# A change to a kernel

A Trainium2 kernel in raw Bass. Each change is traced through the code before it is run; then its result is given, and at the end why.

## The inputs

The reference program's inputs, by name, type and shape:

~~~text
dense_ctx: float32 [2048, 16]
ids: int32 [2048, 40]
tbl_0: float32 [1000, 32]
tbl_1: float32 [1250, 32]
tbl_2: float32 [1000, 32]
tbl_3: float32 [12500, 32]
tbl_4: float32 [1000, 32]
tbl_5: float32 [125000, 32]
tbl_6: float32 [12500, 32]
tbl_7: float32 [1000, 32]
tbl_8: float32 [1000, 32]
tbl_9: float32 [12500, 32]
tbl_10: float32 [12500, 32]
tbl_11: float32 [1000, 32]
tbl_12: float32 [125000, 32]
tbl_13: float32 [1000, 32]
tbl_14: float32 [125000, 32]
tbl_15: float32 [1250, 32]
tbl_16: float32 [125000, 32]
tbl_17: float32 [1250, 32]
tbl_18: float32 [1000, 32]
tbl_19: float32 [1250, 32]
tbl_20: float32 [1000, 32]
tbl_21: float32 [125000, 32]
tbl_22: float32 [125000, 32]
tbl_23: float32 [1000, 32]
tbl_24: float32 [12500, 32]
tbl_25: float32 [125000, 32]
tbl_26: float32 [1000, 32]
tbl_27: float32 [12500, 32]
tbl_28: float32 [1250, 32]
tbl_29: float32 [12500, 32]
tbl_30: float32 [1250, 32]
tbl_31: float32 [1000, 32]
tbl_32: float32 [1000, 32]
tbl_33: float32 [1000, 32]
tbl_34: float32 [1000, 32]
tbl_35: float32 [1250, 32]
tbl_36: float32 [1000, 32]
tbl_37: float32 [1250, 32]
tbl_38: float32 [1000, 32]
tbl_39: float32 [1250, 32]
W_top1: float32 [796, 512]
b_top1: float32 [512]
W_top2: float32 [512, 256]
b_top2: float32 [256]
W_top3: float32 [256, 1]
L0_rec_W: float32 [780, 32, 32]
~~~

## The kernel

This version passes the check below.

~~~python
from contextlib import ExitStack
import numpy as np
import concourse.bass as bass
from concourse import mybir
F32 = mybir.dt.float32
BF16 = mybir.dt.bfloat16
I32 = mybir.dt.int32
I16 = mybir.dt.int16
ACT = mybir.ActivationFunctionType
ALU = mybir.AluOpType
PART = 128
BATCH, FIELDS, EMB, DENSE = 2048, 40, 32, 16
HID1, HID2 = 512, 256
CHUNK = 512
CHUNKS = BATCH // CHUNK
Q = PART // EMB
GROUPS = FIELDS // Q
GATHERS = CHUNK // EMB
PAIRS = FIELDS * (FIELDS - 1) // 2
QUADS = GROUPS * (GROUPS + 1) // 2
TOTAL = CHUNKS * QUADS
PER_KT = EMB // Q
KT = -(-QUADS // PER_KT)
DENSE_ROW = Q * (PER_KT - 1)
M1, M2 = HID1 // PART, HID2 // PART
ROW_SLOTS, ET_SLOTS, PROD_SLOTS = 6, 13, 3
PAIR_BANKS = 3
TRANSPOSE_AHEAD = 2
SUMS_BEHIND = 2
LOADS = [(0, 3), (3, 10), (10, 21), (21, 36), (36, QUADS)]
SPLITS = [(0, 0), (1, 0), (0, 1), (1, 1), (2, 0), (2, 1)]
ROUNDS = [(0, 0), (1, 0), (0, 1), (1, 1), (2, 0), (2, 1)]
LAYERS = [(KT, M1), (M1, M2), (M2, 1)]
MLP_OUTS = M1 + M2 + 1
MLP_STEPS = [(layer_, m_, k_) for layer_, (ins_, outs_) in enumerate(LAYERS)
             for m_ in range(outs_) for k_ in range(ins_)]
def mlp_out(layer, m):
    return sum(outs for _, outs in LAYERS[:layer]) + m
HOT_ROWS = 1000
HOT_FIELDS = [0, 2, 4, 7, 8, 11, 13, 18, 20, 23, 26, 31]
PERM = HOT_FIELDS + [f for f in range(FIELDS) if f not in HOT_FIELDS]
HOT_GROUPS = len(HOT_FIELDS) // Q
HOT_COUNT = (3, 3, 2, 3)
HOTS = [(t, g) for t in range(CHUNKS) for g in range(HOT_COUNT[t])]
GATHERED = [(t, g) for t in range(CHUNKS) for g in range(HOT_COUNT[t], GROUPS)]
UNITS, PARTS_OF = 8, 3
HOT_SLOTS = 4
def quad(n):
    g = max(g for g in range(GROUPS) if g * (g + 1) // 2 <= n)
    return g, n - g * (g + 1) // 2
def quad_of(g, c):
    return g * (g + 1) // 2 + c
def plan_sides():
    sides = {(t, n): [] for t in range(CHUNKS) for n in range(QUADS)}
    for u in range(UNITS):
        sides[0, u // 3].append(("hot", 2, u))
    for t in range(CHUNKS):
        mlp = [("mlp",) + step for step in MLP_STEPS] if t > 0 else []
        ahead = [[("hot", h, u) for u in range(UNITS)] for h, (t_, _) in enumerate(HOTS) if t_ == t + 1]
        first = LAYERS[0][0] * LAYERS[0][1]
        work = mlp[:first] + sum(ahead[:1], []) + mlp[first:] + sum(ahead[1:], [])
        costs = [SIDE_COST[item[0]] for item in work]
        a, b = SIDE_QUADS[t > 0]
        done = 0
        for n in range(a, b, SIDE_STEP):
            share = sum(costs) * min(1.0, (n + SIDE_STEP - a) / (b - a))
            while done < len(work) and (sum(costs[:done + 1]) <= share + 1e-6 or n + SIDE_STEP >= b):
                sides[t, n].append(work[done])
                done += 1
        assert done == len(work)
    return sides
SIDE_COST = {"mlp": 0.9, "hot": 0.7}
SIDE_QUADS = [(12, 54), (3, 53)]
SIDE_STEP = 2
SIDES = plan_sides()
def use_of(t, item):
    return ("hot", item[1]) if item[0] == "hot" else ("mlp", t - 1, mlp_out(item[1], item[2]))
USES = [("hot", 0), ("hot", 1)]
for (t_, n_), items_ in sorted(SIDES.items()):
    for item_ in items_:
        if use_of(t_, item_) not in USES:
            USES.append(use_of(t_, item_))
USE_BEFORE = dict(zip(USES[1:], USES))
FIRST_UNIT = {item[1]: at for at, items in SIDES.items() for item in items if item[0] == "hot" and item[2] == 0}
SHORTENED_AT = {(t, max(0, n - 5)): h for h, (t, n) in FIRST_UNIT.items() if h > 2}
assert len(SHORTENED_AT) == len(HOTS) - 3
def wait(engine, semaphore, count):
    if count > 0:
        engine.wait_ge(semaphore, count)
def hots_until(t, g):
    return sum(h <= (t, g) for h in HOTS)
def gathered_until(t, g):
    return sum(h <= (t, g) for h in GATHERED)
def rows_of(g, c):
    return range(Q) if c < g else range(1, Q)
def first_of_sum(kt, r):
    return next(n for n in range(kt * PER_KT, QUADS) if r in rows_of(*quad(n)))
def last_of_sum(kt, r):
    return [n for n in range(kt * PER_KT, min((kt + 1) * PER_KT, QUADS)) if r in rows_of(*quad(n))][-1]
def build(nc, ids, bases, table, hot_ids, hot_table, dense, wt, w1, b1, w2, b2, w3, out):
    ctx = ExitStack()
    with ctx:
        def sb(name, shape, dt=F32):
            return ctx.enter_context(nc.sbuf_tensor(name, shape, dt))
        def sem(name):
            return ctx.enter_context(nc.semaphore(name))
        weights = sb("weights", [PART, QUADS, PART])
        rows = sb("rows", [PART, ROW_SLOTS, CHUNK])
        eT = sb("eT", [PART, ET_SLOTS, CHUNK])
        prods = sb("prods", [PART, PROD_SLOTS, Q, CHUNK])
        zs = sb("zs", [PART, 2, KT, CHUNK])
        h1s = sb("h1s", [PART, M1, CHUNK])
        h2s = sb("h2s", [PART, M2, CHUNK])
        y_row = sb("y_row", [1, CHUNK])
        w1s = sb("w1s", [PART, KT, HID1])
        w2s = sb("w2s", [PART, M1, HID2])
        w3s = sb("w3s", [PART, M2])
        b1s = sb("b1s", [PART, M1])
        b2s = sb("b2s", [PART, M2])
        idx = sb("idx", [PART, GROUPS, CHUNKS, GATHERS], I32)
        base = sb("base", [PART, GROUPS], I32)
        dense_s = sb("dense_s", [DENSE, CHUNK])
        ids32 = sb("ids32", [PART, Q, CHUNK], I32)
        ids16 = sb("ids16", [PART, 2, Q, CHUNK], I16)
        code = sb("code", [PART, UNITS], I32)
        hot = sb("hot", [PART, HOT_SLOTS, Q, CHUNK], BF16)
        parts = sb("parts", [PART, HOT_GROUPS, PARTS_OF, Q * UNITS * EMB], BF16)
        select = sb("select", [PART, EMB + DENSE_ROW])
        place = sb("place", [DENSE, Q, EMB])
        tps = ctx.enter_context(nc.psum_tensor("tps", [PART, PAIR_BANKS, 2, CHUNK], F32))
        zps = ctx.enter_context(nc.psum_tensor("zps", [PART, CHUNK], F32))
        mlp_ps = ctx.enter_context(nc.psum_tensor("mlp_ps", [PART, CHUNK], F32))
        spare = zs[:, :, :, :].rearrange("p a k c -> p (a k c)")
        group_cols = Q * UNITS * EMB
        raw_parts = [spare[:, g * group_cols:(g + 1) * group_cols] for g in range(HOT_GROUPS)]
        spare_ids = spare[:, HOT_GROUPS * group_cols:HOT_GROUPS * group_cols + Q * CHUNK].bitcast(I32)
        wide_ids = [spare_ids if h == 1 else ids32[:, :, :].rearrange("p q c -> p (q c)") for h in range(len(HOTS))]
        between_banks = [mlp_ps[:, :]] * MLP_OUTS
        last_banks = [mlp_ps[:, :]] + [tps[:, at // 2, at % 2, :] for at in range(MLP_OUTS - 1)]
        ids_loaded = sem("ids_loaded")
        ids_based = sem("ids_based")
        rows_gathered = [sem(f"rows_gathered{s}") for s in range(ROW_SLOTS)]
        w_loaded = [sem(f"w_loaded{s}") for s in range(len(LOADS))]
        hot_ids_loaded = [sem(f"hot_ids_loaded{s}") for s in range(2)]
        hot_table_loaded = [sem(f"hot_table_loaded{g}") for g in range(HOT_GROUPS)]
        ids_short = sem("ids_short")
        rounded = sem("rounded")
        remainder = sem("remainder")
        hot_made = sem("hot_made")
        hot_used = sem("hot_used")
        hot_drained = sem("hot_drained")
        code_built = sem("code_built")
        consts_built = sem("consts_built")
        place_built = sem("place_built")
        mlp_loaded = sem("mlp_loaded")
        dense_loaded = sem("dense_loaded")
        transposed = sem("transposed")
        t_filled = sem("t_filled")
        multiplied = sem("multiplied")
        reduced = sem("reduced")
        z_drained = sem("z_drained")
        mlp_filled = sem("mlp_filled")
        mlp_drained = sem("mlp_drained")
        y_stored = sem("y_stored")
        gather_order = list(dict.fromkeys(g for _, g in GATHERED))
        def based_at(g):
            return gather_order.index(g) + 1
        def slot_free(engine, k):
            if k >= ET_SLOTS:
                t, g = divmod(k - ET_SLOTS, GROUPS)
                engine.wait_ge(multiplied, 2 * (t * QUADS + quad_of(GROUPS - 1, g) + 1))
        def group_there(engine, t, g):
            if g < HOT_COUNT[t]:
                engine.wait_ge(hot_drained, hots_until(t, g))
            else:
                engine.wait_ge(transposed, gathered_until(t, g))
        block = ctx.enter_context(nc.Block())
        @block.sync
        def _(sp):
            def load_ids(h):
                t, g = HOTS[h]
                src = hot_ids[g, t].partition_broadcast(PART)
                sp.dma_start(wide_ids[h], src).then_inc(hot_ids_loaded[h % 2], 16)
            def load_dense(t):
                wait(sp, reduced, (t - 1) * QUADS + PER_KT * (KT - 1) + 1)
                sp.dma_start(dense_s[:, :], dense[:, t * CHUNK:(t + 1) * CHUNK]).then_inc(dense_loaded, 16)
            sp.dma_start(idx[:], ids).then_inc(ids_loaded, 16)
            sp.dma_start(base[:], bases).then_inc(ids_loaded, 16)
            load_ids(0)
            sp.dma_start(raw_parts[0], hot_table[:, 0]).then_inc(hot_table_loaded[0], 16)
            load_ids(1)
            for g in range(1, HOT_GROUPS):
                sp.dma_start(raw_parts[g], hot_table[:, g]).then_inc(hot_table_loaded[g], 16)
            for t in range(CHUNKS):
                load_dense(t)
                for h in range(2, len(HOTS)):
                    if max(0, HOTS[h][0] - 1) == t:
                        sp.wait_ge(ids_short, h if h > 2 else 1)
                        load_ids(h)
        @block.gpsimd
        def _(pool):
            pool.iota(code[:, :], pattern=[[1, UNITS]], base=0, channel_multiplier=UNITS).then_inc(code_built, 1)
            pool.memset(place[:, :, :], 0.0).then_inc(place_built, 1)
            pool.wait_ge(place_built, 1)
            pool.affine_select(out=place[:, :, DENSE_ROW:], in_=place[:, :, DENSE_ROW:], compare_op=ALU.not_equal,
                               fill=1.0, base=0, pattern=[[-Q, Q], [-1, Q]],
                               channel_multiplier=1).then_inc(place_built, 1)
            for k, (t, g) in enumerate(GATHERED):
                wait(pool, ids_based, based_at(g))
                wait(pool, transposed, k - ROW_SLOTS + 1)
                for m in range(GATHERS):
                    pool.indirect_dma_start(
                        rows[:, k % ROW_SLOTS, m * EMB:(m + 1) * EMB], None, table,
                        bass.IndirectOffsetOnAxis(ap=idx[:, g, t, m:m + 1], axis=0),
                    ).then_inc(rows_gathered[k % ROW_SLOTS], 16)
        @block.scalar
        def _(act):
            def split_at(g, part):
                return SPLITS.index((g, part)) + 1
            def drain_z(t, kt):
                act.wait_ge(reduced, t * QUADS + min((kt + 1) * PER_KT, QUADS))
                act.activation(zs[:, t % 2, kt, :], zps[:, :], ACT.Copy).then_inc(z_drained, 1)
            def drain_mlp(t, banks, layer, m):
                out_tile = mlp_out(layer, m)
                act.wait_ge(mlp_filled, t * MLP_OUTS + out_tile + 1)
                if layer < 2:
                    dst, bias = [(h1s, b1s), (h2s, b2s)][layer]
                    act.activation(dst[:, m, :], banks[out_tile], ACT.Relu,
                                   bias=bias[:, m:m + 1]).then_inc(mlp_drained, 1)
                else:
                    wait(act, y_stored, t * 16)
                    act.activation(y_row[:, :], banks[out_tile][0:1, :], ACT.Copy).then_inc(mlp_drained, 1)
                    act.wait_ge(mlp_drained, t * MLP_OUTS + MLP_OUTS)
                    act.dma_start(out[0:1, t * CHUNK:(t + 1) * CHUNK], y_row[:, :]).then_inc(y_stored, 16)
            def shorten(h):
                act.wait_ge(hot_ids_loaded[h % 2], 16 * (h // 2 + 1))
                wait(act, hot_made, (h - 1) * UNITS)
                act.activation(ids16[:, h % 2].rearrange("p q c -> p (q c)"), wide_ids[h],
                               ACT.Copy).then_inc(ids_short, 1)
            def round_part(g, part):
                if part == 0:
                    act.wait_ge(hot_table_loaded[g], 16)
                else:
                    act.wait_ge(remainder, split_at(g, part - 1))
                act.activation(parts[:, g, part, :], raw_parts[g], ACT.Copy).then_inc(rounded, 1)
            def drain_hot(h):
                t, g = HOTS[h]
                act.wait_ge(hot_used, (h + 1) * UNITS)
                slot_free(act, t * GROUPS + g)
                act.activation(eT[:, (t * GROUPS + g) % ET_SLOTS, :], mlp_ps[:, :], ACT.Copy).then_inc(hot_drained, 1)
            def load_weights(a, b):
                for (from_, to), loaded in list(zip(LOADS, w_loaded))[a:b]:
                    act.dma_start(weights[:, from_:to, :], wt[:, from_:to, :]).then_inc(loaded, 16)
            load_weights(0, 1)
            shorten(0)
            round_part(0, 0)
            load_weights(1, 2)
            shorten(1)
            round_part(1, 0)
            round_part(0, 1)
            load_weights(2, len(LOADS))
            round_part(1, 1)
            round_part(2, 0)
            round_part(2, 1)
            for dst, src in ((w1s, w1), (w2s, w2), (w3s, w3), (b1s, b1), (b2s, b2)):
                act.dma_start(dst[:], src).then_inc(mlp_loaded, 16)
            drain_hot(0)
            shorten(2)
            drain_hot(1)
            act.wait_ge(remainder, HOT_GROUPS * (PARTS_OF - 1))
            for at in range(TOTAL):
                t, n = divmod(at, QUADS)
                if (t, n) in SHORTENED_AT:
                    shorten(SHORTENED_AT[t, n])
                if at == QUADS:
                    act.wait_ge(mlp_loaded, 16 * 5)
                summed = at - SUMS_BEHIND
                if summed >= 0 and (summed % QUADS == QUADS - 1 or summed % QUADS % PER_KT == PER_KT - 1):
                    drain_z(summed // QUADS, summed % QUADS // PER_KT)
                for kind, *step in SIDES[t, n]:
                    if kind == "hot":
                        h, u = step
                        if u == UNITS - 1:
                            drain_hot(h)
                    else:
                        layer, m, k = step
                        if k == LAYERS[layer][0] - 1:
                            drain_mlp(t - 1, between_banks, layer, m)
            drain_z(CHUNKS - 1, KT - 1)
            for layer, (_, outs) in enumerate(LAYERS):
                for m in range(outs):
                    drain_mlp(CHUNKS - 1, last_banks, layer, m)
            act.wait_ge(y_stored, 16 * CHUNKS)
        @block.vector
        def _(dve):
            def rest(g, part):
                dve.wait_ge(rounded, ROUNDS.index((g, part)) + 1)
                if part == 1:
                    dve.wait_ge(remainder, SPLITS.index((g, 0)) + 1)
                dst = raw_parts[g] if part == 0 else parts[:, g, 2, :]
                dve.tensor_tensor(dst, raw_parts[g], parts[:, g, part, :], ALU.subtract).then_inc(remainder, 1)
            def make_unit(h, u):
                if u == 0:
                    dve.wait_ge(ids_short, h + 1)
                    if h == 0:
                        dve.wait_ge(code_built, 1)
                wait(dve, hot_used, h * UNITS + u - HOT_SLOTS + 1)
                dve.tensor_scalar(hot[:, (h * UNITS + u) % HOT_SLOTS], ids16[:, h % 2], code[:, u:u + 1], None,
                                  ALU.is_equal).then_inc(hot_made, 1)
            def make_units_of(at):
                for kind, *step in SIDES[divmod(at, QUADS)]:
                    if kind == "hot":
                        make_unit(*step)
            def transpose(k):
                t, g = GATHERED[k]
                dve.wait_ge(rows_gathered[k % ROW_SLOTS], (k // ROW_SLOTS + 1) * (16 * GATHERS))
                slot_free(dve, t * GROUPS + g)
                dve.transpose(eT[:, (t * GROUPS + g) % ET_SLOTS, :], rows[:, k % ROW_SLOTS, :]).then_inc(transposed, 1)
            dve.wait_ge(ids_loaded, 32)
            for g in gather_order:
                group = idx[:, g].rearrange("p t m -> p (t m)")
                dve.tensor_tensor(group, group, base[:, g:g + 1].to_broadcast([PART, CHUNKS * GATHERS]),
                                  ALU.add).then_inc(ids_based, 1)
            dve.memset(select[:, :], 0.0).then_inc(consts_built, 1)
            dve.wait_ge(consts_built, 1)
            for q in range(Q):
                dve.memset(select[EMB * q:EMB * (q + 1), DENSE_ROW + q:DENSE_ROW + q + 1],
                           1.0).then_inc(consts_built, 1)
            rest(0, 0)
            for u in range(2):
                make_unit(0, u)
            rest(1, 0)
            rest(0, 1)
            for u in range(2, UNITS):
                make_unit(0, u)
            rest(1, 1)
            for u in range(UNITS):
                make_unit(1, u)
                if u == 3:
                    rest(2, 0)
            rest(2, 1)
            make_units_of(0)
            done = 0
            for at in range(TOTAL):
                t, n = divmod(at, QUADS)
                g, c = quad(n)
                ahead = min(at + TRANSPOSE_AHEAD, TOTAL - 1)
                ahead = (ahead // QUADS, quad(ahead % QUADS)[0])
                while done < len(GATHERED) and GATHERED[done] <= ahead:
                    transpose(done)
                    done += 1
                if c == 0:
                    group_there(dve, t, g)
                wait(dve, reduced, at - PROD_SLOTS + 1)
                for half in range(2):
                    there = [r for r in rows_of(g, c) if r // 2 == half]
                    pair = (2 * at + half) % PAIR_BANKS
                    dve.wait_ge(t_filled, 2 * at + half + 1)
                    dve.tensor_tensor(prods[:, at % PROD_SLOTS, there[0]:there[-1] + 1, :],
                                      tps[:, pair, there[0] % 2:there[-1] % 2 + 1, :],
                                      eT[:, (t * GROUPS + c) % ET_SLOTS, :].unsqueeze(1).to_broadcast(
                                          [PART, len(there), CHUNK]),
                                      ALU.mult).then_inc(multiplied, 1)
                if at + 1 < TOTAL:
                    make_units_of(at + 1)
        @block.tensor
        def _(pe):
            def transform(at):
                t, n = divmod(at, QUADS)
                g, c = quad(n)
                if t == 0 and n in [a for a, _ in LOADS]:
                    pe.wait_ge(w_loaded[[a for a, _ in LOADS].index(n)], 16)
                if c == 0:
                    group_there(pe, t, g)
                wait(pe, multiplied, 2 * at - 1)
                for half in range(2):
                    for r in [r for r in rows_of(g, c) if r // 2 == half]:
                        part = slice(EMB * r, EMB * (r + 1))
                        last = pe.matmul(tps[:, (2 * at + half) % PAIR_BANKS, r % 2, :], weights[part, n, :],
                                         eT[part, (t * GROUPS + g) % ET_SLOTS, :], start=True, stop=True)
                    last.then_inc(t_filled, 1)
            def add_dense(t):
                pe.wait_ge(dense_loaded, 16 * (t + 1))
                if t == 0:
                    pe.wait_ge(place_built, 2)
                for r in range(Q):
                    pe.matmul(zps[EMB * r:EMB * (r + 1), :], place[:, r, :],
                              dense_s[:, :], start=True, stop=False)
            def reduce(at):
                t, n = divmod(at, QUADS)
                kt, slot = divmod(n, PER_KT)
                if slot == 0:
                    wait(pe, z_drained, t * KT + kt)
                    if kt == KT - 1:
                        add_dense(t)
                pe.wait_ge(multiplied, 2 * at + 2)
                for r in rows_of(*quad(n)):
                    off = DENSE_ROW - Q * slot
                    last = pe.matmul(zps[EMB * r:EMB * (r + 1), :], select[:, off:off + EMB],
                                     prods[:, at % PROD_SLOTS, r, :],
                                     start=kt < KT - 1 and n == first_of_sum(kt, r), stop=n == last_of_sum(kt, r))
                last.then_inc(reduced, 1)
            def bank_free(use):
                kind, *before = USE_BEFORE[use]
                if kind == "hot":
                    pe.wait_ge(hot_drained, before[0] + 1)
                else:
                    pe.wait_ge(mlp_drained, before[0] * MLP_OUTS + before[1] + 1)
            def look_up(h, u):
                t, g = HOTS[h]
                at = h * UNITS + u
                if u == 0 and h > 0:
                    bank_free(("hot", h))
                pe.wait_ge(hot_made, at + 1)
                for part in range(PARTS_OF):
                    if t == 0 and u == 0:
                        if part < 2:
                            pe.wait_ge(rounded, ROUNDS.index((g, part)) + 1)
                        else:
                            pe.wait_ge(remainder, SPLITS.index((g, 1)) + 1)
                    for q in range(Q):
                        col = (q * UNITS + u) * EMB
                        last = pe.matmul(mlp_ps[EMB * q:EMB * (q + 1), :], parts[:, g, part, col:col + EMB],
                                         hot[:, at % HOT_SLOTS, q, :], start=u == 0 and part == 0,
                                         stop=u == UNITS - 1 and part == PARTS_OF - 1)
                last.then_inc(hot_used, 1)
            def mlp(t, banks, layer, m, k):
                out_tile = mlp_out(layer, m)
                if k == 0 and banks is between_banks:
                    bank_free(("mlp", t, out_tile))
                if m == 0 and layer > 0:
                    pe.wait_ge(mlp_drained, t * MLP_OUTS + mlp_out(layer - 1, k) + 1)
                if layer == 0 and m == 0:
                    pe.wait_ge(z_drained, t * KT + k + 1)
                w = [w1s, w2s][layer][:, k, m * PART:(m + 1) * PART] if layer < 2 else w3s[:, k:k + 1]
                x = [zs[:, t % 2, k, :], h1s[:, k % M1, :], h2s[:, k % M2, :]][layer]
                dst = banks[out_tile] if layer < 2 else banks[out_tile][0:1, :]
                end = k == LAYERS[layer][0] - 1
                last = pe.matmul(dst, w, x, start=k == 0, stop=end)
                if end:
                    last.then_inc(mlp_filled, 1)
            for h in range(2):
                for u in range(UNITS):
                    look_up(h, u)
            pe.wait_ge(consts_built, 1 + Q)
            for at in range(TOTAL):
                t, n = divmod(at, QUADS)
                transform(at)
                if at >= SUMS_BEHIND:
                    reduce(at - SUMS_BEHIND)
                if at == QUADS:
                    pe.wait_ge(mlp_loaded, 16 * 5)
                for kind, *step in SIDES[t, n]:
                    if kind == "hot":
                        look_up(*step)
                    else:
                        mlp(t - 1, between_banks, *step)
            for at in range(TOTAL - SUMS_BEHIND, TOTAL):
                reduce(at)
            wait(pe, mlp_drained, (CHUNKS - 1) * MLP_OUTS)
            for layer, (ins, outs) in enumerate(LAYERS):
                for k in range(ins):
                    for m in range(outs):
                        mlp(CHUNKS - 1, last_banks, layer, m, k)
def kernel(**inputs):
    import concourse.bacc as bacc
    from concourse.bass_utils import run_bass_kernel_spmd
    x = {name: np.asarray(a) for name, a in inputs.items()}
    ids = x["ids"][:, PERM].reshape(CHUNKS, GATHERS, EMB, GROUPS, Q).transpose(4, 2, 3, 0, 1)
    ids = ids.reshape(PART, GROUPS, CHUNKS, GATHERS)
    tables = [x[f"tbl_{f}"] for f in range(FIELDS)]
    first = np.cumsum([0] + [len(a) for a in tables[:-1]], dtype=np.int32)
    bases = np.repeat(first[PERM].reshape(GROUPS, Q).T, EMB, axis=0)
    hot_ids = x["ids"][:, HOT_FIELDS].reshape(CHUNKS, CHUNK, HOT_GROUPS, Q).transpose(2, 0, 3, 1)
    hot_table = np.zeros((HOT_GROUPS, Q, PART * UNITS, EMB), tables[0].dtype)
    for at, f in enumerate(HOT_FIELDS):
        hot_table[at // Q, at % Q, :HOT_ROWS] = tables[f]
    hot_table = hot_table.reshape(HOT_GROUPS, Q, PART, UNITS * EMB).transpose(2, 0, 1, 3)
    number = {}
    for a in range(FIELDS):
        for b in range(a + 1, FIELDS):
            number[a, b] = len(number)
    w = x["L0_rec_W"]
    wt = np.zeros((Q, EMB, QUADS, Q, EMB), w.dtype)
    w1 = np.zeros((KT, PART, HID1), x["W_top1"].dtype)
    for n in range(QUADS):
        g, c = quad(n)
        for r in range(Q):
            for q in range(Q if c < g else r):
                a, b = PERM[c * Q + q], PERM[g * Q + r]
                k = number[min(a, b), max(a, b)]
                wt[r, :, n, q, :] = w[k].T if a < b else w[k]
                w1[n // PER_KT, EMB * r + Q * (n % PER_KT) + q] = x["W_top1"][k]
    for d in range(DENSE):
        w1[KT - 1, EMB * (d // Q) + DENSE_ROW + d % Q] = x["W_top1"][PAIRS + d]
    arrays = {
        "ids": ids,
        "bases": bases,
        "table": np.concatenate(tables),
        "hot_ids": hot_ids.reshape(HOT_GROUPS, CHUNKS, Q * CHUNK),
        "hot_table": hot_table.reshape(PART, HOT_GROUPS, Q * UNITS * EMB),
        "dense": x["dense_ctx"].T,
        "wt": wt.reshape(PART, QUADS, PART),
        "w1": w1.transpose(1, 0, 2),
        "b1": x["b_top1"].reshape(M1, PART).T,
        "w2": x["W_top2"].reshape(M1, PART, HID2).transpose(1, 0, 2),
        "b2": x["b_top2"].reshape(M2, PART).T,
        "w3": x["W_top3"].reshape(M2, PART).T,
    }
    arrays = {f"in_{name}": np.ascontiguousarray(a) for name, a in arrays.items()}
    nc = bacc.Bacc("TRN2", target_bir_lowering=False, num_devices=1)
    aps = {name: nc.dram_tensor(name, a.shape, mybir.dt.from_np(a.dtype), kind="ExternalInput").ap()
           for name, a in arrays.items()}
    out = nc.dram_tensor("out_y", (BATCH, 1), F32, kind="ExternalOutput").ap()
    build(nc, aps["in_ids"], aps["in_bases"], aps["in_table"], aps["in_hot_ids"],
          aps["in_hot_table"], aps["in_dense"], aps["in_wt"],
          aps["in_w1"], aps["in_b1"], aps["in_w2"], aps["in_b2"], aps["in_w3"], out.rearrange("b o -> o b"))
    r = run_bass_kernel_spmd(nc, [arrays], core_ids=[0])
    return r.results[0]["out_y"]
~~~

## The check

Each version is built for the chip and then run in the instruction-level simulator with its race detector on. The run must end, and the outputs must be finite and agree with the reference within bounds. A version can fail by a data race, a semaphore race, a deadlock, NaN or inf, wrong values, a read of memory that it has not written, or a refusal by the build. The simulator fills memory that was never written with NaN and refuses most reads of bytes that still belong to an earlier tile. The race detector takes semaphore waits and drains, with what follows from them, as order. Queue order serves between TensorE's matmuls and transposes, except in the row-tile case below; on another engine it does not order a compute instruction's write after an earlier compute instruction's read, whatever the distance. It also counts as data races, when nothing orders them, two engines on one PSUM bank and 32-partition quadrant, reads included; two matmuls from different row tiles of one tiling mode into one bank and quadrant; and two Pool instructions in which different Q7 cores both read or both write the same 16 partitions, the cores being counted from each operand's start partition. A wait on an engine's compute instruction covers its earlier compute instructions. Most reads of SBUF or PSUM bytes last written under another tensor's name are refused, padding included.

## Change 1, to the kernel above

~~~diff
--- before.py
+++ after.py
@@ -17,19 +17,52 @@
 GROUPS = FIELDS // Q
 GATHERS = CHUNK // EMB
 PAIRS = FIELDS * (FIELDS - 1) // 2
-QUADS = GROUPS * (GROUPS + 1) // 2
-TOTAL = CHUNKS * QUADS
 PER_KT = EMB // Q
-KT = -(-QUADS // PER_KT)
 DENSE_ROW = Q * (PER_KT - 1)
 M1, M2 = HID1 // PART, HID2 // PART
+def plan_quads():
+    def inside(g, rs):
+        others = [q for q in range(Q) if q not in rs]
+        return [(r, (g, g, tuple(sorted(rs[at + 1:] + others)))) for at, r in enumerate(rs)]
+    def packed(a, b, c, d):
+        a, b, c, d = inside(a, [0, 1, 2]), inside(b, [3, 0, 1]), inside(c, [2, 3, 0]), inside(d, [1, 2, 3])
+        return [dict(a + b[:1]), dict(b[1:] + c[:2]), dict(c[2:] + d)]
+    quads = []
+    for g in range(1, GROUPS):
+        quads += [{r: (g, c, tuple(range(Q))) for r in range(Q)} for c in range(g)]
+        if g == 1:
+            a, b = inside(0, [0, 1, 2]), inside(1, [2, 3, 0])
+            quads += [dict(a[:2] + b[:2]), dict(a[2:] + b[2:])]
+        elif (g - 1) % Q == 0:
+            quads += packed(*range(g - Q + 1, g + 1))
+    return quads
+QUAD = plan_quads()
+QUADS = len(QUAD)
+TOTAL = CHUNKS * QUADS
+KT = -(-QUADS // PER_KT)
+assert QUADS % PER_KT < PER_KT and sum(len(qs) for quad in QUAD for _, _, qs in quad.values()) == PAIRS
+def groups_of(n):
+    return {g for entry in QUAD[n].values() for g in entry[:2]}
+def first_quad(g):
+    return next(n for n in range(QUADS) if g in groups_of(n))
+def last_quad(g):
+    return [n for n in range(QUADS) if g in groups_of(n)][-1]
+def halves_of(n):
+    halves = []
+    for half in range(2):
+        there = [(r, QUAD[n][r][1]) for r in (2 * half, 2 * half + 1) if r in QUAD[n]]
+        if len(there) == 2 and there[0][1] == there[1][1]:
+            halves.append([(there[0][1], there[0][0], there[1][0])])
+        else:
+            halves.append([(c, r, r) for r, c in there])
+    assert all(halves)
+    return halves
 ROW_SLOTS, ET_SLOTS, PROD_SLOTS = 6, 13, 3
 PAIR_BANKS = 3
 TRANSPOSE_AHEAD = 2
-SUMS_BEHIND = 2
 LOADS = [(0, 3), (3, 10), (10, 21), (21, 36), (36, QUADS)]
-SPLITS = [(0, 0), (1, 0), (0, 1), (1, 1), (2, 0), (2, 1)]
-ROUNDS = [(0, 0), (1, 0), (0, 1), (1, 1), (2, 0), (2, 1)]
+SPLITS = [(0, 0), (0, 1), (1, 0), (1, 1), (2, 0), (2, 1)]
+ROUNDS = [(0, 0), (0, 1), (1, 0), (1, 1), (2, 0), (2, 1)]
 LAYERS = [(KT, M1), (M1, M2), (M2, 1)]
 MLP_OUTS = M1 + M2 + 1
 MLP_STEPS = [(layer_, m_, k_) for layer_, (ins_, outs_) in enumerate(LAYERS)
@@ -40,50 +73,52 @@
 HOT_FIELDS = [0, 2, 4, 7, 8, 11, 13, 18, 20, 23, 26, 31]
 PERM = HOT_FIELDS + [f for f in range(FIELDS) if f not in HOT_FIELDS]
 HOT_GROUPS = len(HOT_FIELDS) // Q
-HOT_COUNT = (3, 3, 2, 3)
+HOT_COUNT = (3, 3, 2, 2)
 HOTS = [(t, g) for t in range(CHUNKS) for g in range(HOT_COUNT[t])]
 GATHERED = [(t, g) for t in range(CHUNKS) for g in range(HOT_COUNT[t], GROUPS)]
 UNITS, PARTS_OF = 8, 3
 HOT_SLOTS = 4
-def quad(n):
-    g = max(g for g in range(GROUPS) if g * (g + 1) // 2 <= n)
-    return g, n - g * (g + 1) // 2
-def quad_of(g, c):
-    return g * (g + 1) // 2 + c
+def batches(steps):
+    tiles = {}
+    for step in steps:
+        tiles.setdefault(step[1:4], []).append(step)
+    cut = []
+    for tile in tiles.values():
+        starts = list(range(0, len(tile) - 1, 2))
+        cut += [tile[a:b] for a, b in zip(starts, starts[1:] + [len(tile)])]
+    return cut
 def plan_sides():
-    sides = {(t, n): [] for t in range(CHUNKS) for n in range(QUADS)}
+    sides = {at: [] for at in range(0, TOTAL, 2)}
     for u in range(UNITS):
-        sides[0, u // 3].append(("hot", 2, u))
+        sides[u // (UNITS // 2) * 2].append(("hot", 2, u))
     for t in range(CHUNKS):
-        mlp = [("mlp",) + step for step in MLP_STEPS] if t > 0 else []
-        ahead = [[("hot", h, u) for u in range(UNITS)] for h, (t_, _) in enumerate(HOTS) if t_ == t + 1]
+        mlp = [("mlp", t - 1) + step for step in MLP_STEPS] if t > 0 else []
+        ahead = [[[("hot", h, u)] for u in range(UNITS)] for h, (t_, _) in enumerate(HOTS) if t_ == t + 1]
         first = LAYERS[0][0] * LAYERS[0][1]
-        work = mlp[:first] + sum(ahead[:1], []) + mlp[first:] + sum(ahead[1:], [])
-        costs = [SIDE_COST[item[0]] for item in work]
-        a, b = SIDE_QUADS[t > 0]
+        work = batches(mlp[:first]) + sum(ahead[:1], []) + batches(mlp[first:]) + sum(ahead[1:], [])
+        costs = [sum(SIDE_COST[item[0]] for item in block) for block in work]
+        a, b = (t * QUADS + n for n in SIDE_QUADS[t > 0])
+        cycles = [at for at in sides if a <= at < b]
         done = 0
-        for n in range(a, b, SIDE_STEP):
-            share = sum(costs) * min(1.0, (n + SIDE_STEP - a) / (b - a))
-            while done < len(work) and (sum(costs[:done + 1]) <= share + 1e-6 or n + SIDE_STEP >= b):
-                sides[t, n].append(work[done])
+        for cycle, at in enumerate(cycles):
+            share = sum(costs) * (cycle + 1) / len(cycles)
+            while done < len(work) and sum(costs[:done]) + costs[done] / 2 <= share:
+                if sides[at] and work[done][0][0] == "mlp":
+                    break
+                sides[at] += work[done]
                 done += 1
         assert done == len(work)
     return sides
-SIDE_COST = {"mlp": 0.9, "hot": 0.7}
-SIDE_QUADS = [(12, 54), (3, 53)]
-SIDE_STEP = 2
+SIDE_COST = {"mlp": 0.9, "hot": 0.82}
+SIDE_QUADS = [(8, QUADS - 1), (3, QUADS - 1)]
 SIDES = plan_sides()
-def use_of(t, item):
-    return ("hot", item[1]) if item[0] == "hot" else ("mlp", t - 1, mlp_out(item[1], item[2]))
-USES = [("hot", 0), ("hot", 1)]
-for (t_, n_), items_ in sorted(SIDES.items()):
-    for item_ in items_:
-        if use_of(t_, item_) not in USES:
-            USES.append(use_of(t_, item_))
+def use_of(item):
+    return ("hot", item[1]) if item[0] == "hot" else ("mlp", item[1], mlp_out(item[2], item[3]))
+USES = list(dict.fromkeys([("hot", 0), ("hot", 1)] + [use_of(item) for at in SIDES for item in SIDES[at]]))
 USE_BEFORE = dict(zip(USES[1:], USES))
 FIRST_UNIT = {item[1]: at for at, items in SIDES.items() for item in items if item[0] == "hot" and item[2] == 0}
-SHORTENED_AT = {(t, max(0, n - 5)): h for h, (t, n) in FIRST_UNIT.items() if h > 2}
-assert len(SHORTENED_AT) == len(HOTS) - 3
+SHORTENED_AT = {at - 4: h for h, at in FIRST_UNIT.items() if h > 2}
+assert len(SHORTENED_AT) == len(HOTS) - 3 and min(SHORTENED_AT) >= 0
 def wait(engine, semaphore, count):
     if count > 0:
         engine.wait_ge(semaphore, count)
@@ -91,12 +126,10 @@
     return sum(h <= (t, g) for h in HOTS)
 def gathered_until(t, g):
     return sum(h <= (t, g) for h in GATHERED)
-def rows_of(g, c):
-    return range(Q) if c < g else range(1, Q)
 def first_of_sum(kt, r):
-    return next(n for n in range(kt * PER_KT, QUADS) if r in rows_of(*quad(n)))
+    return next(n for n in range(kt * PER_KT, QUADS) if r in QUAD[n])
 def last_of_sum(kt, r):
-    return [n for n in range(kt * PER_KT, min((kt + 1) * PER_KT, QUADS)) if r in rows_of(*quad(n))][-1]
+    return [n for n in range(kt * PER_KT, min((kt + 1) * PER_KT, QUADS)) if r in QUAD[n]][-1]
 def build(nc, ids, bases, table, hot_ids, hot_table, dense, wt, w1, b1, w2, b2, w3, out):
     ctx = ExitStack()
     with ctx:
@@ -168,12 +201,13 @@
         def slot_free(engine, k):
             if k >= ET_SLOTS:
                 t, g = divmod(k - ET_SLOTS, GROUPS)
-                engine.wait_ge(multiplied, 2 * (t * QUADS + quad_of(GROUPS - 1, g) + 1))
-        def group_there(engine, t, g):
-            if g < HOT_COUNT[t]:
-                engine.wait_ge(hot_drained, hots_until(t, g))
-            else:
-                engine.wait_ge(transposed, gathered_until(t, g))
+                engine.wait_ge(multiplied, 2 * (t * QUADS + last_quad(g) + 1))
+        def groups_there(engine, t, n):
+            for g in sorted(groups_of(n)):
+                if first_quad(g) == n and g < HOT_COUNT[t]:
+                    engine.wait_ge(hot_drained, hots_until(t, g))
+                elif first_quad(g) == n:
+                    engine.wait_ge(transposed, gathered_until(t, g))
         block = ctx.enter_context(nc.Block())
         @block.sync
         def _(sp):
@@ -184,19 +218,31 @@
             def load_dense(t):
                 wait(sp, reduced, (t - 1) * QUADS + PER_KT * (KT - 1) + 1)
                 sp.dma_start(dense_s[:, :], dense[:, t * CHUNK:(t + 1) * CHUNK]).then_inc(dense_loaded, 16)
+            def load_weights(a, b):
+                for (from_, to), loaded in list(zip(LOADS, w_loaded))[a:b]:
+                    sp.dma_start(weights[:, from_:to, :], wt[:, from_:to, :]).then_inc(loaded, 16)
+            def load_table(g):
+                sp.dma_start(raw_parts[g], hot_table[:, g]).then_inc(hot_table_loaded[g], 16)
             sp.dma_start(idx[:], ids).then_inc(ids_loaded, 16)
             sp.dma_start(base[:], bases).then_inc(ids_loaded, 16)
+            load_table(0)
             load_ids(0)
-            sp.dma_start(raw_parts[0], hot_table[:, 0]).then_inc(hot_table_loaded[0], 16)
+            load_table(1)
             load_ids(1)
-            for g in range(1, HOT_GROUPS):
-                sp.dma_start(raw_parts[g], hot_table[:, g]).then_inc(hot_table_loaded[g], 16)
+            load_weights(0, 1)
+            load_table(2)
+            load_weights(1, 2)
             for t in range(CHUNKS):
-                load_dense(t)
                 for h in range(2, len(HOTS)):
                     if max(0, HOTS[h][0] - 1) == t:
-                        sp.wait_ge(ids_short, h if h > 2 else 1)
+                        if h == 2:
+                            sp.wait_ge(hot_made, UNITS)
+                        else:
+                            sp.wait_ge(ids_short, h)
                         load_ids(h)
+                    if h == 2 and t == 0:
+                        load_weights(2, len(LOADS))
+                load_dense(t)
         @block.gpsimd
         def _(pool):
             pool.iota(code[:, :], pattern=[[1, UNITS]], base=0, channel_multiplier=UNITS).then_inc(code_built, 1)
@@ -248,44 +294,38 @@
                 act.wait_ge(hot_used, (h + 1) * UNITS)
                 slot_free(act, t * GROUPS + g)
                 act.activation(eT[:, (t * GROUPS + g) % ET_SLOTS, :], mlp_ps[:, :], ACT.Copy).then_inc(hot_drained, 1)
-            def load_weights(a, b):
-                for (from_, to), loaded in list(zip(LOADS, w_loaded))[a:b]:
-                    act.dma_start(weights[:, from_:to, :], wt[:, from_:to, :]).then_inc(loaded, 16)
-            load_weights(0, 1)
+            round_part(0, 0)
+            round_part(0, 1)
             shorten(0)
-            round_part(0, 0)
-            load_weights(1, 2)
+            round_part(1, 0)
             shorten(1)
-            round_part(1, 0)
-            round_part(0, 1)
-            load_weights(2, len(LOADS))
             round_part(1, 1)
-            round_part(2, 0)
-            round_part(2, 1)
             for dst, src in ((w1s, w1), (w2s, w2), (w3s, w3), (b1s, b1), (b2s, b2)):
                 act.dma_start(dst[:], src).then_inc(mlp_loaded, 16)
             drain_hot(0)
+            round_part(2, 0)
             shorten(2)
             drain_hot(1)
+            round_part(2, 1)
             act.wait_ge(remainder, HOT_GROUPS * (PARTS_OF - 1))
-            for at in range(TOTAL):
-                t, n = divmod(at, QUADS)
-                if (t, n) in SHORTENED_AT:
-                    shorten(SHORTENED_AT[t, n])
-                if at == QUADS:
+            for at in range(0, TOTAL, 2):
+                if at in SHORTENED_AT:
+                    shorten(SHORTENED_AT[at])
+                if at == QUADS // 2 * 2:
                     act.wait_ge(mlp_loaded, 16 * 5)
-                summed = at - SUMS_BEHIND
-                if summed >= 0 and (summed % QUADS == QUADS - 1 or summed % QUADS % PER_KT == PER_KT - 1):
-                    drain_z(summed // QUADS, summed % QUADS // PER_KT)
-                for kind, *step in SIDES[t, n]:
+                for kind, *step in SIDES[at]:
+                    if kind == "mlp":
+                        t, layer, m, k = step
+                        if k == LAYERS[layer][0] - 1:
+                            drain_mlp(t, between_banks, layer, m)
+                for summed in (at - 1, at):
+                    if summed >= 0 and (summed % QUADS == QUADS - 1 or summed % QUADS % PER_KT == PER_KT - 1):
+                        drain_z(summed // QUADS, summed % QUADS // PER_KT)
+                for kind, *step in SIDES[at]:
                     if kind == "hot":
                         h, u = step
                         if u == UNITS - 1:
                             drain_hot(h)
-                    else:
-                        layer, m, k = step
-                        if k == LAYERS[layer][0] - 1:
-                            drain_mlp(t - 1, between_banks, layer, m)
             drain_z(CHUNKS - 1, KT - 1)
             for layer, (_, outs) in enumerate(LAYERS):
                 for m in range(outs):
@@ -300,15 +340,17 @@
                 dst = raw_parts[g] if part == 0 else parts[:, g, 2, :]
                 dve.tensor_tensor(dst, raw_parts[g], parts[:, g, part, :], ALU.subtract).then_inc(remainder, 1)
             def make_unit(h, u):
-                if u == 0:
+                short = h > 0 or u >= 2
+                if h == 0 and u == 0:
+                    dve.wait_ge(hot_ids_loaded[0], 16)
+                    dve.wait_ge(code_built, 1)
+                elif u == (2 if h == 0 else 0):
                     dve.wait_ge(ids_short, h + 1)
-                    if h == 0:
-                        dve.wait_ge(code_built, 1)
                 wait(dve, hot_used, h * UNITS + u - HOT_SLOTS + 1)
-                dve.tensor_scalar(hot[:, (h * UNITS + u) % HOT_SLOTS], ids16[:, h % 2], code[:, u:u + 1], None,
-                                  ALU.is_equal).then_inc(hot_made, 1)
+                dve.tensor_scalar(hot[:, (h * UNITS + u) % HOT_SLOTS], ids16[:, h % 2] if short else ids32[:, :, :],
+                                  code[:, u:u + 1], None, ALU.is_equal).then_inc(hot_made, 1)
             def make_units_of(at):
-                for kind, *step in SIDES[divmod(at, QUADS)]:
+                for kind, *step in SIDES[at]:
                     if kind == "hot":
                         make_unit(*step)
             def transpose(k):
@@ -329,55 +371,54 @@
             rest(0, 0)
             for u in range(2):
                 make_unit(0, u)
-            rest(1, 0)
             rest(0, 1)
             for u in range(2, UNITS):
                 make_unit(0, u)
+                if u == 4:
+                    rest(1, 0)
             rest(1, 1)
             for u in range(UNITS):
                 make_unit(1, u)
-                if u == 3:
-                    rest(2, 0)
+            rest(2, 0)
             rest(2, 1)
             make_units_of(0)
             done = 0
             for at in range(TOTAL):
                 t, n = divmod(at, QUADS)
-                g, c = quad(n)
                 ahead = min(at + TRANSPOSE_AHEAD, TOTAL - 1)
-                ahead = (ahead // QUADS, quad(ahead % QUADS)[0])
+                ahead = (ahead // QUADS, max(max(groups_of(n)) for n in range(ahead % QUADS + 1)))
                 while done < len(GATHERED) and GATHERED[done] <= ahead:
                     transpose(done)
                     done += 1
-                if c == 0:
-                    group_there(dve, t, g)
+                groups_there(dve, t, n)
                 wait(dve, reduced, at - PROD_SLOTS + 1)
-                for half in range(2):
-                    there = [r for r in rows_of(g, c) if r // 2 == half]
+                for half, banks in enumerate(halves_of(n)):
                     pair = (2 * at + half) % PAIR_BANKS
                     dve.wait_ge(t_filled, 2 * at + half + 1)
-                    dve.tensor_tensor(prods[:, at % PROD_SLOTS, there[0]:there[-1] + 1, :],
-                                      tps[:, pair, there[0] % 2:there[-1] % 2 + 1, :],
-                                      eT[:, (t * GROUPS + c) % ET_SLOTS, :].unsqueeze(1).to_broadcast(
-                                          [PART, len(there), CHUNK]),
-                                      ALU.mult).then_inc(multiplied, 1)
-                if at + 1 < TOTAL:
+                    for c, r, to in banks:
+                        last = dve.tensor_tensor(prods[:, at % PROD_SLOTS, r:to + 1, :],
+                                                 tps[:, pair, r % 2:to % 2 + 1, :],
+                                                 eT[:, (t * GROUPS + c) % ET_SLOTS, :].unsqueeze(1).to_broadcast(
+                                                     [PART, to - r + 1, CHUNK]),
+                                                 ALU.mult)
+                    last.then_inc(multiplied, 1)
+                if at % 2 == 1 and at + 1 < TOTAL:
                     make_units_of(at + 1)
         @block.tensor
         def _(pe):
             def transform(at):
                 t, n = divmod(at, QUADS)
-                g, c = quad(n)
                 if t == 0 and n in [a for a, _ in LOADS]:
                     pe.wait_ge(w_loaded[[a for a, _ in LOADS].index(n)], 16)
-                if c == 0:
-                    group_there(pe, t, g)
+                groups_there(pe, t, n)
                 wait(pe, multiplied, 2 * at - 1)
                 for half in range(2):
-                    for r in [r for r in rows_of(g, c) if r // 2 == half]:
-                        part = slice(EMB * r, EMB * (r + 1))
-                        last = pe.matmul(tps[:, (2 * at + half) % PAIR_BANKS, r % 2, :], weights[part, n, :],
-                                         eT[part, (t * GROUPS + g) % ET_SLOTS, :], start=True, stop=True)
+                    for r in (2 * half, 2 * half + 1):
+                        if r in QUAD[n]:
+                            part = slice(EMB * r, EMB * (r + 1))
+                            slot = (t * GROUPS + QUAD[n][r][0]) % ET_SLOTS
+                            last = pe.matmul(tps[:, (2 * at + half) % PAIR_BANKS, r % 2, :], weights[part, n, :],
+                                             eT[part, slot, :], start=True, stop=True)
                     last.then_inc(t_filled, 1)
             def add_dense(t):
                 pe.wait_ge(dense_loaded, 16 * (t + 1))
@@ -394,7 +435,7 @@
                     if kt == KT - 1:
                         add_dense(t)
                 pe.wait_ge(multiplied, 2 * at + 2)
-                for r in rows_of(*quad(n)):
+                for r in sorted(QUAD[n]):
                     off = DENSE_ROW - Q * slot
                     last = pe.matmul(zps[EMB * r:EMB * (r + 1), :], select[:, off:off + EMB],
                                      prods[:, at % PROD_SLOTS, r, :],
@@ -443,20 +484,23 @@
                 for u in range(UNITS):
                     look_up(h, u)
             pe.wait_ge(consts_built, 1 + Q)
-            for at in range(TOTAL):
-                t, n = divmod(at, QUADS)
+            for at in range(0, TOTAL, 2):
                 transform(at)
-                if at >= SUMS_BEHIND:
-                    reduce(at - SUMS_BEHIND)
-                if at == QUADS:
+                steps = [item for item in SIDES[at] if item[0] == "mlp"]
+                if at == QUADS // 2 * 2:
                     pe.wait_ge(mlp_loaded, 16 * 5)
-                for kind, *step in SIDES[t, n]:
+                for _, t, layer, m, k in steps:
+                    mlp(t, between_banks, layer, m, k)
+                if not steps and at > 0:
+                    reduce(at - 1)
+                transform(at + 1)
+                if steps:
+                    reduce(at - 1)
+                reduce(at)
+                for kind, *step in SIDES[at]:
                     if kind == "hot":
                         look_up(*step)
-                    else:
-                        mlp(t - 1, between_banks, *step)
-            for at in range(TOTAL - SUMS_BEHIND, TOTAL):
-                reduce(at)
+            reduce(TOTAL - 1)
             wait(pe, mlp_drained, (CHUNKS - 1) * MLP_OUTS)
             for layer, (ins, outs) in enumerate(LAYERS):
                 for k in range(ins):
@@ -484,9 +528,8 @@
     wt = np.zeros((Q, EMB, QUADS, Q, EMB), w.dtype)
     w1 = np.zeros((KT, PART, HID1), x["W_top1"].dtype)
     for n in range(QUADS):
-        g, c = quad(n)
-        for r in range(Q):
-            for q in range(Q if c < g else r):
+        for r, (g, c, qs) in QUAD[n].items():
+            for q in qs:
                 a, b = PERM[c * Q + q], PERM[g * Q + r]
                 k = number[min(a, b), max(a, b)]
                 wt[r, :, n, q, :] = w[k].T if a < b else w[k]
~~~

### Trace

1. The diff, in order.
- `plan_quads`, `QUAD`, `groups_of`, `first_quad`, `last_quad`, `halves_of`: new quad list; `QUADS`, `TOTAL`, `KT`, last `LOADS` range.
- `SPLITS`, `ROUNDS` reordered; `HOT_COUNT` ends in 2, not 3.
- `batches`, `plan_sides`, `USES`, `SHORTENED_AT`: sides are keyed by even `at`.
- `slot_free`, `groups_there`: waits on `multiplied`, `hot_drained`, `transposed`.
- sync: weight loads move here; `load_ids(2)` waits `hot_made`.
- scalar: new order of rounds, shortens and drains; two-quad cycles.
- vector: units 0 and 1 of hot 0 read `ids32`; one or two products per half.
- tensor: two transforms per cycle, reduces and side work rearranged.
- host: `wt` and `w1` filled from `QUAD`.

2. Quad list. Off-diagonal quads number 1+2+...+9 = 45. At g=1 two more follow, at g=5 and g=9 three each, so `QUADS` = 53, `TOTAL` = 212 and `KT` = 7. Pairs: 45·16 + 10·6 = 780 = `PAIRS`, so the assert holds. The first numbers are n=0: (1,0) on all rows; n=1: rows 0,1 of group 0 and rows 2,3 of group 1; n=2: rows 2 (group 0) and 0 (group 1); n=3: (2,0); n=4: (2,1). Every half is non-empty, since quad 2 has rows 0 and 2.

3. Does a partial or mixed quad corrupt the sums? Quad 2 writes `tps` bank halves for r%2=0 only, and `halves_of(2)` reads only those. Mixed halves issue two products, with `multiplied` on the second; a wait on it covers the earlier one. `first_of_sum(0, r)` is 0 for every row. In the last kt the slots are 0..4, so dense rows at 28..31 stay clear. Unfilled q entries of `wt` and `w1` are zeros. That closes by arithmetic.

4. Side-plan asserts. The MLP gives 4·3 + 2·2 + 1 = 17 batches over 24 or 25 cycles, one per cycle, and the last share equals the full cost, so the list is used up. Hot items of later chunks start from at=8 or later, so `at - 4` is not negative. Nothing stops the build here.

5. Start-up order of rounds. ACT runs (0,0), (0,1), (1,0), (1,1), (2,0), (2,1), as `ROUNDS` says; DVE runs `rest` in that same order, as `SPLITS` says. ACT `round_part(0, 1)` waits remainder 1, which DVE `rest(0, 0)` gives after rounded 1. `rest(1, 0)` comes after unit 4 and waits rounded 3; ACT reaches that after `shorten(0)`. `rest(2, 0)` waits rounded 5, which ACT gives after `drain_hot(0)`; that needs `hot_used` 8, already reachable. No cycle here.

6. Is `ids32` overwritten early? Units 0 and 1 of hot 0 read it behind `hot_ids_loaded[0]` 16. `load_ids(2)` waits `hot_made` 8, which covers those reads, and unit 2 waited `ids_short` 1, which covers ACT's read of it. `shorten(2)` needs `hot_ids_loaded[0]` = 32 and `hot_made` 8. Both are met. SP sends `load_weights(0, 1)` and `(1, 2)` before that wait, so transforms 0 to 9 have their loads.

7. Now the placing of hot 2's units. `sides[u // (UNITS // 2) * 2].append(("hot", 2, u))`: u=0..3 give key 0, u=4..7 give key 2. Hot 2 is (0, 2), group 2 of chunk 0. Which transform needs it first? From step 2, groups of quads 0, 1 and 2 are only 0 and 1, and quad 3 is (2,0). So `first_quad(2)` = 3, and `groups_there(pe, 0, 3)` takes the branch `g < HOT_COUNT[t]`, 2 < 3, issuing `engine.wait_ge(hot_drained, hots_until(t, g))` with count 3.

8. PE cycle at=0: `transform(0)`, no reduce, `transform(1)` (waits multiplied 1), `reduce(0)` (multiplied 2), then `look_up(2, 0..3)`. DVE made units 0..3 in `make_units_of(0)`, waiting `hot_used` up to 16, which the two preliminary look-up loops supply. `bank_free(("hot", 2))` waits `hot_drained` 2, given by `drain_hot(1)`. After the cycle `hot_used` = 20 and `hot_drained` = 2.

9. PE cycle at=2: `transform(2)` waits multiplied 3. `SIDES[2]` holds no MLP item, so `steps` is empty and `reduce(1)` follows. Next is `transform(at + 1)`, that is `transform(3)`, which waits `hot_drained` >= 3. The loop `for kind, *step in SIDES[at]` with `look_up(2, 4)` to `look_up(2, 7)` comes after it in PE program.

10. Can some other line raise `hot_drained` to 3? Only `drain_hot` increments it, once each on ACT. The preamble drains hots 0 and 1. The third is `drain_hot(2)`, called by ACT at at=2 for u=7, and it begins with `act.wait_ge(hot_used, (h + 1) * UNITS)`, count 24. `hot_used` is incremented only by `last.then_inc(hot_used, 1)` in `look_up`: 16 + 4 = 20 so far. The other four lie behind PE's own blocked wait. The Trainium skill on TensorE allows weight loads to be pulled ahead, but matmuls start and complete in program order, so a later look-up cannot pass.

11. Does DVE break the ring? After at=1 it makes units 4..7, waiting `hot_used` 17..20, which are met; it then finishes at=2 and, at at=3, waits `hot_drained` 3 as well. SP and Pool supply neither semaphore. The ring is PE `hot_drained` 3 → ACT `hot_used` 24 → PE `look_up(2, 7)`.

12. Remaining places. The later gathered groups use `transposed`, and the `TRANSPOSE_AHEAD` scan reaches each group before its quad. `HOT_COUNT` of 2 in chunk 3 sends group 2 through gathers already supported in chunk 2. Nothing there is met before the ring.

13. Weighing: the circular wait stands on every schedule, in the second PE cycle, with no data-dependent part. No earlier race or refusal was found. The forecast is a deadlock at `transform(3)`.

Verdict before the run: it deadlocks (chance of passing: 3 in 100).

### Result

The version deadlocked.

~~~text
DeadlockException: Deadlock detected!
simulate(): machine quiescent with 6 timeline(s) still parked — deadlock:
  Core 0: ACT waits for PE, PE waits for ACT.
  Core 0: ACT is stuck at I-1621 (Activation, kernel.py:296): hot_used (Sem122) is 20 and must be >= 24. PE I-3503 (Matmult, kernel.py:464) would add 1, but comes 18 instructions after I-3483, where PE is stuck; 59 more instructions would add to it.
  Core 0: PE is stuck at I-3483 (EventSemaphore, just before kernel.py:420): hot_drained (Sem123) is 2 and must be >= 3. ACT I-1621 (Activation, kernel.py:296) would add 1, but ACT is stuck at it; 7 more instructions would add to it.
  Core 0: DVE is stuck at I-1885 (EventSemaphore, just before kernel.py:399): hot_drained (Sem123) is 2 and must be >= 3. ACT I-1621 (Activation, kernel.py:296) would add 1, but ACT is stuck at it; 7 more instructions would add to it.
  Core 0: SP is stuck at I-69 (DMACopy, kernel.py:217): ids_short (Sem118) is 3 and must be >= 4. ACT I-1624 (Activation, kernel.py:284) would add 1, but comes 2 instructions after I-1621, where ACT is stuck; 6 more instructions would add to it.
  Core 0: PL is stuck at I-442 (RegisterMove, just before kernel.py:258): transposed (Sem129) is 1 and must be >= 2. DVE I-1901 (StreamTranspose, kernel.py:360) would add 1, but comes 9 instructions after I-1885, where DVE is stuck; 28 more instructions would add to it.
~~~

## Trying a fix

Steps 9 to 11 found this: `hot_used` stops at 20 of 24 and `hot_drained` at 2 of 3. The change split hot 2 over keys 0 and 2, so the second half must be looked up before `transform(3)`; DVE already makes those units before product 2.

~~~diff
--- before.py
+++ after.py
@@ -494,4 +494,7 @@
                 if not steps and at > 0:
                     reduce(at - 1)
+                if at == 2:
+                    for _, *step in SIDES[at]:
+                        look_up(*step)
                 transform(at + 1)
                 if steps:
@@ -499,5 +502,5 @@
                 reduce(at)
                 for kind, *step in SIDES[at]:
-                    if kind == "hot":
+                    if kind == "hot" and at != 2:
                         look_up(*step)
             reduce(TOTAL - 1)
~~~

DVE makes units 4 to 7 after quad 1, needing only `hot_used` 20, and ACT has no earlier wait in cycle 2. PE then reaches 24, ACT drains hot 2, and `transform(3)` proceeds. `SIDES[2]` holds only hot items, and every later hot is complete before its chunk begins, so no other cycle needs the new order. The risk is a hidden fault in later cycles; counts of z drains, loads and slots were recounted and hold. Chance of passing: 88 in 100.

The patched version passed the check.

The pass confirms that the order of `SIDES[2]`'s look-ups was the only fault the check finds; it was not run on a chip. The patch cures it: `drain_hot(2)` gets its count before PE waits. Quad list, side plan and two-quad cycles stay. In cycle 2, PE has no other work between the last look-up and the wait for ACT's drain; `transform(3)` and `reduce(2)` stood behind that wait before the patch too. Moving hot 2 into the start-up loops on PE, DVE and ACT would be another place to mend.

## Why change 1 failed

The deciding rule is that each engine meets its waits in its own order, so a producer behind a blocked wait on the same engine cannot release it. It comes from the code and the message; the Trainium skill on TensorE keeps matmuls in program order, so a chip would hang too (not run).

In the earlier passing kernel the units sat at quads 0, 1 and 2 (`u // 3`), and side work followed each single transform, so all eight preceded quad 3.

The trace in hindsight. The forecast was right, for the right cause. Steps 7 to 11 decided it, and they hold. The message prints the counts and places the next `hot_used` increment after PE's wait; the keys come from the code. Recounted: 53 quads, `KT` 7, 780 pairs, 17 MLP batches, and waits of 17 to 20 for units 4 to 7. The first result confirms steps 5 and 6 as far as start-up, which ran through to the second PE cycle. The patched version leaves the quad list, the side plan and `HOT_COUNT` as they were, so its pass bears out the conclusions of steps 2, 3, 4 and 12 in the simulator.

To carry over. When a loop is regrouped so that two steps run before the side work that used to follow each one, check that every producer in the side work is still issued, on the same in-order engine, before the first step whose wait depends on it.
